# A change to a kernel

A Trainium2 kernel in Tile for eight cores. Each change is traced through the code before it is run; then its result is given, and at the end why.

## The inputs

From the reference program:

~~~python
kernel_name = 'mk_adj_preln_d1_adj_r2_330335'
_drawn_inputs = setup_float32
def setup_float32(seed: int=0):
    np.random.seed(seed)
    _w = jnp.asarray
    def _rec_inputs():
        import jax
        import jax.numpy as jnp
        _gk = jax.random.key(0)
        x = -0.003407 + 1.001 * jax.random.normal(jax.random.fold_in(_gk, 1), (64, 128, 128), jnp.float32)
        _a = jax.random.bernoulli(jax.random.fold_in(_gk, 2), 0.015625, (64, 128, 128))
        _a = jnp.logical_or(_a, jnp.swapaxes(_a, -1, -2))
        _a = jnp.logical_or(_a, jnp.eye(128, dtype=bool))
        _af = _a.astype(jnp.float32)
        _af = _af * jax.random.uniform(jax.random.fold_in(_gk, 3), (64, 128, 128), jnp.float32, 0.05, 1)
        adj = _af
        return (x, adj)
    x, adj = _rec_inputs()
    def _L0_gnn_setup():
        import jax, jax.numpy as jnp
        import numpy as np
        B, S, H, HID = (1, 512, 128, 128)
        LN_EPS = 1e-05
        def _layernorm(y, gamma, beta):
            mu = jnp.mean(y, axis=-1, keepdims=True)
            var = jnp.mean(jnp.square(y - mu), axis=-1, keepdims=True)
            return (y - mu) * jax.lax.rsqrt(var + LN_EPS) * gamma + beta
        key = jax.random.key(0)
        ks = jax.random.split(key, 8)
        x = jax.random.normal(ks[0], (B, S, H), dtype=jnp.float32)
        adj = jax.random.uniform(ks[1], (B, S, S), dtype=jnp.float32)
        W1 = jax.random.normal(ks[2], (2 * H, HID), dtype=jnp.float32) / np.sqrt(2 * H)
        b1 = jnp.zeros((HID,), dtype=jnp.float32)
        W2 = jax.random.normal(ks[3], (HID, HID), dtype=jnp.float32) / np.sqrt(HID)
        b2 = jnp.zeros((HID,), dtype=jnp.float32)
        gamma = jnp.ones((HID,), dtype=jnp.float32)
        beta = jnp.zeros((HID,), dtype=jnp.float32)
        return {'x': x, 'adj': adj, 'W1': W1, 'b1': b1, 'W2': W2, 'b2': b2, 'gamma': gamma, 'beta': beta}
    _L0_gnn_all = _L0_gnn_setup()
    _L0_gnn_in = {k: v for k, v in _L0_gnn_all.items() if k in ('W1', 'b1', 'W2', 'b2', 'gamma', 'beta')}
    del _L0_gnn_all
    return {'x': x, 'adj': adj, 'L0_gnn_W1': _L0_gnn_in['W1'], 'L0_gnn_b1': _L0_gnn_in['b1'], 'L0_gnn_W2': _L0_gnn_in['W2'], 'L0_gnn_b2': _L0_gnn_in['b2'], 'L0_gnn_gamma': _L0_gnn_in['gamma'], 'L0_gnn_beta': _L0_gnn_in['beta']}
def setup_float32(seed=0):
    import zlib
    import numpy as np
    out = dict(_drawn_inputs(seed))
    spreads = {'L0_gnn_b1': (0.0, 0.1),
     'L0_gnn_b2': (0.0, 0.1),
     'L0_gnn_gamma': (1.0, 0.2),
     'L0_gnn_beta': (0.0, 0.1)}
    factors = {}
    for name, (base, spread) in spreads.items():
        noise = np.random.default_rng([zlib.crc32(name.encode()), seed]).standard_normal(out[name].shape)
        drawn = base * np.exp(spread * noise) if base else spread * noise
        out[name] = jnp.asarray(drawn.astype(out[name].dtype))
    for name, factor in factors.items():
        out[name] = (out[name] * factor).astype(out[name].dtype)
    return out
def setup_inputs():
    return {k: jnp.asarray(v).astype(jnp.bfloat16) for k, v in setup_float32(0).items()}
~~~

## The kernel

This version passes the check below. Lines that stand in the diff are not repeated here, as marked.

~~~python
# ... lines 1 to 5 stand in the diff
BF = mybir.dt.bfloat16
F32 = mybir.dt.float32
I32 = mybir.dt.int32
U16 = mybir.dt.uint16
ALU = mybir.AluOpType
ACT = mybir.ActivationFunctionType
AX = mybir.AxisListType
LN_EPS = 1e-5
class Plan:
    SLOTS = {"O": 2, "P": 2, "Y": 2, "W": 1, "V": 1}
    def __init__(self):
# ... lines 17 to 26 stand in the diff
        for n, t in tasks.items():
            for d in t["deps"]:
                if d in tasks:
                    succ[d].append(n)
                else:
                    assert d in self.done, (n, d)
        late = {}
        def latest(n):
            if n not in late:
                t = tasks[n]
                end = min([latest(m) - (0.13 if tasks[m]["eng"] == t["eng"] else 0.2) for m in succ[n]]
                          + [1e3 if t["due"] is None else t["due"]])
                late[n] = end - t["dur"] - t["lag"]
            return late[n]
        for n in tasks:
            latest(n)
        free = dict(start)
        rings = {k: [0.0] * v for k, v in self.SLOTS.items()}
        left, seq = dict(tasks), []
        while left:
            ready = {}
            for n, t in left.items():
# ... lines 49 to 54 stand in the diff
                    at = max(at, rings[t["alloc"]][0])
                for d in t["deps"]:
                    e, f = self.done[d]
                    at = max(at, f + (0.13 if e == t["eng"] else 0.0 if e == "-" else 0.2))
                ready.setdefault(t["eng"], []).append((at, late[n], n))
            best = None
            for eng, c in ready.items():
                first = min(c)[0]
                at, _, n = min((x for x in c if x[0] <= first + 0.12), key=lambda x: x[1])
                if best is None or at < best[0]:
                    best = at, n
            at, n = best
            t = left.pop(n)
            free[t["eng"]] = at + t["dur"]
            self.done[n] = t["eng"], at + t["dur"] + t["lag"]
            if t["alloc"]:
                rings[t["alloc"]].pop(0)
            if t["frees"]:
                rings[t["frees"]].append(at + t["dur"] + 0.2)
            seq.append(t)
        return seq
def input_shard_spec():
    c = ("core_a", "core_b", "hbm")
    return {"x": (c, None, None), "adj": (c, None, None)}
def kernel(tc, ins, outs):
    nc = tc.nc
    x, adj = ins["x"], ins["adj"]
    W1, b1, W2, b2 = ins["L0_gnn_W1"], ins["L0_gnn_b1"], ins["L0_gnn_W2"], ins["L0_gnn_b2"]
    gamma, beta = ins["L0_gnn_gamma"], ins["L0_gnn_beta"]
    out = outs[0]
    NB, T = 8, 6
    V = 16 - T
    BIG = float(1 << 23)
    NORM = [(0, 2), (2, 4), (4, 8)]
    SEND = [(0, 2), (2, 4), (4, 6), (6, 7), (7, 8)]
    with ExitStack() as es:
        const = es.enter_context(tc.sbuf_pool(name="const", bufs=1))
        work = es.enter_context(tc.sbuf_pool(name="work", bufs=4))
        deep = es.enter_context(tc.sbuf_pool(name="deep", bufs=10))
        keep = es.enter_context(tc.sbuf_pool(name="keep", bufs=10))
        dram = es.enter_context(tc.tile_pool(name="dram", bufs=1, space=MemoryType.DRAM))
        psb = es.enter_context(tc.psum_pool(name="psb", bufs=2))
        pso = es.enter_context(tc.psum_pool(name="pso", bufs=2))
        ps1 = es.enter_context(tc.psum_pool(name="ps1", bufs=1))
        def ctile(name, shape, dt):
            return const.tile(shape, dt, name=name)
        x_sb = ctile("x_sb", [128, NB, 128], BF)
        a_sb = ctile("a_sb", [128, NB, 128], BF)
        w1_sb = ctile("w1_sb", [128, 2, 128], BF)
        w2_sb = ctile("w2_sb", [128, 128], BF)
        rows = ctile("rows", [128, 3, 128], BF)
        cols = ctile("cols", [128, 2], BF)
        for n, (lo, hi) in enumerate(NORM):
            nc.sync.dma_start(out=x_sb[:, lo:hi, :], in_=x[lo:hi].rearrange("b i h -> i b h"))
            eng = nc.scalar if n < 2 else nc.sync
            eng.dma_start(out=a_sb[:, lo:hi, :], in_=adj[lo:hi].rearrange("b i j -> i b j"))
            if n == 0:
                nc.sync.dma_start(out=w1_sb[:], in_=W1[:, :].rearrange("(c h) k -> h c k", c=2))
        nc.sync.dma_start(out=w2_sb[:], in_=W2[:, :])
        def iota(t, pattern, base, cm):
            nc.gpsimd.iota(t[:], pattern=pattern, base=base, channel_multiplier=cm,
                           allow_small_or_imprecise_dtypes=True)
        jrow = ctile("jrow", [128, 128], F32)
        iota(jrow, [[-1, 128]], (1 << 23) + 127, 0)
        ident = ctile("ident", [128, 128], BF)
        nc.gpsimd.memset(ident[:], 0.0)
        nc.gpsimd.affine_select(out=ident[:], in_=ident[:], compare_op=ALU.not_equal, fill=1.0,
                                base=0, pattern=[[-1, 128]], channel_multiplier=1)
        jcol = ctile("jcol", [128, 1], F32)
        iota(jcol, [[0, 1]], 127 * 512, -512)
        nc.gpsimd.dma_start(out=rows[:, 0, :], in_=b2[:].partition_broadcast(128))
        nc.gpsimd.dma_start(out=cols[:, 0:1], in_=b1[:].unsqueeze(1))
        nc.gpsimd.dma_start(out=cols[:, 1:2], in_=b2[:].unsqueeze(1))
        for n, v in enumerate((gamma, beta)):
            nc.gpsimd.dma_start(out=rows[:, 1 + n, :], in_=v[:].partition_broadcast(128))
        ecol = ctile("ecol", [128, 1], F32)
        iota(ecol, [[0, 1]], 0, 1)
        vrow = ctile("vrow", [128, V], F32)
        iota(vrow, [[1, V]], 0, 0)
        tri = ctile("tri", [128, 128], BF)
        nc.gpsimd.memset(tri[:], 1.0)
        nc.gpsimd.affine_select(out=tri[:], in_=tri[:], compare_op=ALU.is_ge, fill=0.0,
                                base=0, pattern=[[1, 128]], channel_multiplier=-1)
        fld = ctile("fld", [128, NB, 2, 17], BF)
        nc.gpsimd.memset(fld[:], 0.0)
# ... lines 140 to 145 stand in the diff
        nc.vector.memset(ones[:], 1.0 / 128)
        hT = ctile("hT", [128, NB, 128], BF)
        hh = ctile("hh", [128, NB, 2, 128], BF)
        key = ctile("key", [128, NB, 128], F32)
        key2 = ctile("key2", [128, NB, 128], F32)
        mx = ctile("mx", [128, NB, 16], F32)
# ... lines 152 to 170 stand in the diff
            st = work.tile([128, 4, 6], F32, name="st")
            mv = work.tile([128, 4, 2], F32, name="mv")
            rs = work.tile([128, 2, 4], F32, name="rs")
            xn = work.tile([128, 4, 128], BF, name="xn")
            pT, pH = [None], {}
            def stats():
                for n in range(m):
                    nc.vector.bn_stats(st[:, n, :], x_sb[:, lo + n, :])
                for n in range(m):
# ... lines 180 to 187 stand in the diff
                if g < 1:
                    nc.scalar.activation(xn[:, n, :], x_sb[:, lo + n, :], ACT.Identity,
                                         scale=rs[:, 0, n:n + 1], bias=rs[:, 1, n:n + 1])
                else:
                    nc.gpsimd.tensor_scalar(xn[:, n, :], x_sb[:, lo + n, :], rs[:, 0, n:n + 1],
                                            rs[:, 1, n:n + 1], op0=ALU.mult, op1=ALU.add)
            def turn():
                pT[0] = pso.tile([128, 4, 128], BF, name="pT", tag="O")
                for n in range(m):
                    nc.tensor.transpose(pT[0][:, n, :], xn[:, n, :], ident[:])
            def relu():
                nc.scalar.activation(hT[:, lo:hi, :], pT[0][:, 0:m, :], ACT.Relu)
            def project(q):
                pH[q] = psb.tile([128, 2, 2, 128], F32, name="pH", tag="Y")
                for n in range(2):
                    nc.tensor.matmul(pH[q][:, n], lhsT=hT[:, lo + q + n, :], rhs=w1_sb[:], start=True, stop=True)
            def keep_h(q):
                nc.scalar.activation(hh[:, lo + q:lo + q + 2], pH[q][:], ACT.Copy)
            def keys():
# ... lines 207 to 218 stand in the diff
            add(f"hT{g}", "ACT", 0.04 + 0.11 * m, relu, [f"pT{g}"], frees="O")
# ... lines 220 to 226 stand in the diff
            n = (hi - lo) * T
            jf = work.tile([128, 4 * T], BF, name="jf")
            jT = work.tile([4 * T, 128], BF, name="jT")
            jd = dram.tile([4 * T, 128], BF, name=f"jd{lo}")
            pJ = [None]
            def pack():
                nc.vector.tensor_copy(jf[:, 0:n].rearrange("p (b t) -> p b t", t=T), fld[:, lo:hi, 0, 0:T])
            def turn():
                pJ[0] = pso.tile([128, 128], BF, name="pJ", tag="O")
                nc.tensor.transpose(pJ[0][0:n, :], jf[:, 0:n], ident[:])
            def take():
                nc.scalar.activation(jT[0:n, :], pJ[0][0:n, :], ACT.Copy)
            def put():
                nc.sync.dma_start(out=jd[0:n, :], in_=jT[0:n, :])
            def spread(b):
                units[b].jb = keep.tile([128, T, 128], BF, name="jB")
                nc.sync.dma_start(out=units[b].jb[:].rearrange("p t i -> p (t i)"),
                                  in_=jd[(b - lo) * T:(b - lo + 1) * T, :]
                                  .rearrange("t i -> (t i)").partition_broadcast(128))
            add(f"jf{lo}", "DVE", 0.07, pack, [f"keys{group[lo]}"])
            add(f"pJ{lo}", "PE", 0.11, turn, [f"jf{lo}"], alloc="O")
            add(f"jT{lo}", "ACT", 0.16, take, [f"pJ{lo}"], frees="O")
            add(f"jd{lo}", "SP", 0.4, put, [f"jT{lo}"], lag=1.6)
            for b in range(lo, hi):
                add(f"jB{b}", "SP", 0.6, lambda b=b: spread(b), [f"jd{lo}"], lag=1.9)
        w2c = ctile("w2c", [128, 128], BF)
        w2g = ctile("w2g", [128, 129], BF)
        nc.gpsimd.memset(w2g[:, 128:129], 0.0)
        b2g = ctile("b2g", [128, 128], F32)
# ... lines 256 to 271 stand in the diff
        add("fold", "Pool", 1.4, fold, ["w2c", "gb"])
        def cuts(n):
# ... lines 274 to 281 stand in the diff
                self.jb = pso.tile([128, 8, 128], BF, name="pA", tag="O")
                for t in range(self.n):
                    nc.tensor.transpose(self.jb[:, t, :], self.jcols(t).to_broadcast([128, 128]), ident[:])
            def onehot(self):
                n = self.n
                self.P = deep.tile([128, 8, 128], BF, name="P")
                nc.vector.tensor_scalar(self.P[:, 0:n, :], self.jb[:, 0:n, :], jcol[:], None, op0=ALU.is_equal)
            def pre(self, q):
                lo, hi = cuts(self.n)[q]
                self.pP[q] = psb.tile([128, 4, 128], F32, name="pP", tag="P")
                self.pre_mm(self.pP[q], self.P, lo, hi)
            def relu(self, q):
                lo, hi = cuts(self.n)[q]
                if q == 0:
                    self.h = deep.tile([128, 8, 128], BF, name="h")
                    self.sq = deep.tile([128, 8, 128], BF, name="sq")
                nc.scalar.activation(self.h[:, lo:hi, :], self.pP[q][:, 0:hi - lo, :], ACT.Relu, bias=b1c[:])
            def y(self, q):
                lo, hi = cuts(self.n)[q]
                self.pY[q] = psb.tile([128, 4, 128], F32, name="pY", tag="Y")
                nc.tensor.matmul(self.pY[q][:, 0:hi - lo, :], lhsT=w2c[:], rhs=self.h[:, lo:hi, :],
                                 start=True, stop=True)
            def square(self, q):
                lo, hi = cuts(self.n)[q]
                nc.scalar.activation(self.sq[:, lo:hi, :], self.pY[q][:, 0:hi - lo, :], ACT.Square, bias=b2c[:])
            def var(self):
                self.pV = ps1.tile([128, 8], F32, name="pV", tag="V")
                for t in range(self.n):
                    nc.tensor.matmul(self.pV[:, t:t + 1], lhsT=self.sq[:, t, :], rhs=ones[:],
                                     start=True, stop=True)
# ... lines 312 to 325 stand in the diff
                    nc.tensor.transpose(self.pW[:, t, :], self.w[:, t:t + 1].to_broadcast([128, 128]), ident[:])
            def weighted(self):
                n = self.n
                self.wh = deep.tile([128, 8, 128], BF, name="wh")
                nc.vector.tensor_tensor(self.wh[:, 0:n, :], self.pW[:, 0:n, :], self.h[:, 0:n, :], op=ALU.mult)
        E = ctile("E", [128, NB, 128], BF)
        ET = ctile("ET", [128, NB, 128], BF)
        Y2 = ctile("Y2", [128, NB, 130], BF)
        sel = ctile("sel", [128, 4, NB, V], F32)
        F = ctile("F", [128, NB, 2, V + 1], F32)
        rk = ctile("rk", [128, NB], F32)
# ... lines 337 to 354 stand in the diff
                ps["E"] = pso.tile([128, 4, 128], F32, name="pE", tag="O")
                for n, b in enumerate(range(lo, hi)):
                    nc.tensor.matmul(ps["E"][:, n, :], lhsT=c2[:, b:b + 1].to_broadcast([128, 128]), rhs=tri[:],
                                     start=True, stop=True)
            def steps():
                nc.vector.tensor_scalar(H[:, sl, 1:129], ps["E"][:], ecol[:], None, op0=ALU.is_le)
            def before():
                ps["o"] = pso.tile([128, 4], F32, name="pO2", tag="O")
                nc.tensor.matmul(ps["o"][:], lhsT=tri[:], rhs=c2[:, sl], start=True, stop=True)
            def first():
                nc.vector.tensor_tensor(fld[:, sl, 0, 16], ps["o"][:], c2[:, sl], op=ALU.subtract)
            def rows_of():
                nc.vector.tensor_tensor(ET[:, sl], H[:, sl, 0:128], H[:, sl, 1:129], op=ALU.subtract)
            def turn():
                ps["T"] = pso.tile([128, 4, 128], BF, name="pE2", tag="O")
                for n, b in enumerate(range(lo, hi)):
                    nc.tensor.transpose(ps["T"][:, n, :], ET[:, b, :], ident[:])
            def take():
                nc.scalar.activation(E[:, sl], ps["T"][:], ACT.Copy)
            def fetch():
                ps["F"] = pso.tile([128, 4, 2, V + 1], F32, name="pF", tag="O")
                for n, b in enumerate(range(lo, hi)):
                    nc.tensor.matmul(ps["F"][:, n], lhsT=E[:, b, :], rhs=fld[:, b, :, T:17], start=True, stop=True)
            def take_f():
# ... lines 379 to 395 stand in the diff
            add(f"o2{k}", "DVE", 0.07, first, [f"pO2{k}"], frees="O")
# ... lines 397 to 409 stand in the diff
                                 rhs=hT[:, b, :].unsqueeze(1).to_broadcast([128, hi - lo, 128]),
                                 start=True, stop=False)
                nc.tensor.matmul(pP[:, 0:hi - lo, :], lhsT=hh[:, b, 1, :], rhs=P[:, lo:hi, :],
                                 start=False, stop=True)
            return Unit(T, lambda t: jr(b, t), pre, adjs[:, b, 0:T])
        def edge_unit(lo, hi):
            def pre(pP, P, t0, t1):
                for t in range(t0, t1):
                    nc.tensor.matmul(pP[:, t - t0, :], lhsT=hh[:, lo + t, 0, :], rhs=E[:, lo + t, :],
                                     start=True, stop=False)
                    nc.tensor.matmul(pP[:, t - t0, :], lhsT=hh[:, lo + t, 1, :], rhs=P[:, t, :],
                                     start=False, stop=True)
            return Unit(hi - lo, lambda t: jv[:, lo + t:lo + t + 1], pre, av[:, lo:hi])
        mine = ctile("mine", [128, NB, 128], BF)
        def stage(name, u, jdep, hdeps, adep):
            n = u.n
            f = n / 6
            if jdep.startswith("jB"):
                add(f"hot{name}", "DVE", 0.33, u.onehot, [jdep])
            else:
                add(f"A{name}", "PE", 0.5 * f, u.A, [jdep], alloc="O")
                add(f"hot{name}", "DVE", 0.53 * f + 0.04, u.onehot, [f"A{name}"], frees="O")
            for q in (0, 1):
                add(f"pre{name}_{q}", "PE", 0.45 * f, lambda q=q: u.pre(q), [f"hot{name}"] + hdeps, alloc="P")
                add(f"relu{name}_{q}", "ACT", 0.15 + 0.31 * f, lambda q=q: u.relu(q), [f"pre{name}_{q}", "b1c"],
                    frees="P")
                add(f"y{name}_{q}", "PE", 0.22 * f, lambda q=q: u.y(q), [f"relu{name}_{q}", "w2c"], alloc="Y")
                add(f"sq{name}_{q}", "ACT", 0.15 + 0.31 * f, lambda q=q: u.square(q), [f"y{name}_{q}", "b2c"],
# ... lines 438 to 444 stand in the diff
        units = {b: slot_unit(b) for b in range(NB)}
        units["a"], units["b"] = edge_unit(0, 4), edge_unit(4, 8)
        for g in range(len(NORM)):
            norm(g)
# ... lines 449 to 462 stand in the diff
            u = units[name]
            stage(name, u, f"ent{lo}", [f"E{lo}"] + [hsrc[b] for b in range(lo, lo + 4)], f"av{lo}")
            def project(u=u):
                u.pY2 = pso.tile([128, 4, 128], F32, name="pY2", tag="O")
                for t in range(4):
                    nc.tensor.matmul(u.pY2[:, t, :], lhsT=u.wh[:, t, :], rhs=w2g[:, 0:128], start=True, stop=True)
            add(f"yw{name}", "DVE", 0.07,
                lambda u=u, lo=lo: nc.vector.tensor_copy(Y2[:, lo:lo + 4, 128], u.w[:, 0:4]), [f"weigh{name}"])
            add(f"pY2{name}", "PE", 0.35, project, [f"wh{name}", "fold"], alloc="O")
# ... lines 472 to 499 stand in the diff
            for arm in tc.SwitchCoreId([mybir.EngineType.Pool]):
                rank = arm.logical % 8
                if rank:
                    dst = logical_to_physical_core_id(arm.logical - rank, arm.node_id_4, trn_type="TRN2")
                    pa = PhysicalAddress.from_phys(dst)
                    cc.remote_dma(every[:, rank, lo:hi, :], mine[:, lo:hi, :],
                                  remote_sem=cc.sems[n], pid=pa.pnc, routing_id=pa.rid,
                                  dma_engine_mask=get_dma_mask_from_physical(arm.pa.phys, dst))
                else:
                    if n == 0:
                        cc.wait_entry_barrier(synchronizes=[every[:]])
                    inc = 0
                    for lg in range(1, 8):
                        src = logical_to_physical_core_id(arm.logical + lg, arm.node_id_4, trn_type="TRN2")
                        inc += get_dma_mask_from_physical(src, arm.pa.phys).bit_count()
                    cc.wait_inc(cc.sems[n], inc, acquire=[every[:, :, lo:hi, :]])
            nc.sync.dma_start(out=out_v[:, 0, lo:hi, :], in_=mine[:, lo:hi, :])
            for b in range(lo, hi):
                nc.sync.dma_start(out=out_v[:, 1:8, b, :], in_=every[:, 1:8, b, :])
        for n, (lo, hi) in enumerate(SEND):
            add(f"send{n}", "Pool", 0.7, lambda n=n: send(n),
                [f"mine{b}" for b in range(lo, hi)] + ([f"send{n - 1}"] if n else [f"clear{r}" for r in range(1, 8)]),
                due=33 + 2 * hi)
# ... lines 523 to 531 stand in the diff
~~~

## The check

Each version is built for the chip and then run in the instruction-level simulator with its race detector on. The run must end, and the outputs must be finite and agree with the reference within bounds. A version can fail by a data race, a semaphore race, a deadlock, NaN or inf, wrong values, a read of memory that it has not written, or a refusal by the build. The simulator fills memory that was never written with NaN and refuses most reads of bytes that still belong to an earlier tile. Tile gives a tile its slot at its first write; tiles of one tag take their slots in the order in which the code first writes them, while other ready work may be reordered; a deadlock over slots is found when the kernel is built.

## Change 1, to the kernel above

~~~diff
--- before.py
+++ after.py
@@ -1,5 +1,5 @@
 from contextlib import ExitStack
-from concourse import mybir
+from concourse import bass, mybir
 from concourse.bass import MemoryType
 from concourse.libnrt import PhysicalAddress
 from concourse.replica_groups import get_dma_mask_from_physical, logical_to_physical_core_id
@@ -17,10 +17,11 @@
         self.tasks, self.done = {}, {}
     def given(self, name, at):
         self.done[name] = ("-", at)
-    def add(self, name, eng, dur, fn, deps=(), alloc=None, frees=None, lag=0.0, due=None):
+    def add(self, name, eng, dur, fn, deps=(), alloc=None, frees=None, lag=0.0, due=None,
+            quiet=None):
         assert name not in self.tasks, name
         self.tasks[name] = dict(name=name, eng=eng, dur=dur, fn=fn, deps=list(deps), alloc=alloc, frees=frees,
-                                lag=lag, due=due)
+                                lag=lag, due=due, quiet=quiet)
     def order(self, start):
         tasks = self.tasks
         succ = {n: [] for n in tasks}
@@ -49,6 +50,10 @@
                 if any(d in left for d in t["deps"]):
                     continue
                 at = free[t["eng"]]
+                if t["quiet"]:
+                    if len(rings[t["quiet"]]) < self.SLOTS[t["quiet"]]:
+                        continue
+                    at = max(at, *rings[t["quiet"]])
                 if t["alloc"]:
                     if not rings[t["alloc"]]:
                         continue
@@ -140,6 +145,10 @@
         H = ctile("H", [128, NB, 129], BF)
         nc.gpsimd.memset(H[:, :, 0:1], 1.0)
         every = ctile("every", [128, 8, NB, 128], BF)
+        last = ctile("last", [128, 1], BF)
+        nc.gpsimd.memset(last[:], 0.0)
+        nc.gpsimd.affine_select(out=last[:], in_=last[:], compare_op=ALU.not_equal, fill=-1.0,
+                                base=-127, pattern=[[0, 1]], channel_multiplier=1)
         eps = ctile("eps", [128, 1], F32)
         nc.vector.memset(eps[:], LN_EPS)
         ones = ctile("ones", [128, 1], BF)
@@ -152,19 +161,29 @@
         sh = ctile("sh", [128, NB, 16], I32)
         sh16 = sh[:].bitcast(U16).rearrange("p b (t c) -> p b t c", c=2)
         adjs = sh[:].bitcast(BF).rearrange("p b (t c) -> p b t c", c=2)[:, :, :, 1]
-        sa = ctile("sa", [128, NB], F32)
-        xp = ctile("xp", [128, NB, 128], F32)
+        sa = ctile("sa", [128, NB], BF)
+        saT = ctile("saT", [NB, 128], BF)
+        betas = ctile("betas", [NB, NB, 128], BF)
+        nz = ctile("nz", [128, NB, 128], BF)
+        over = ctile("over", [128, NB], BF)
+        flag = ctile("flag", [1, 2], F32)
+        flag_i = ctile("flag_i", [1, 1], I32)
         def jr(b, t):
             return fld[:, b, 0, t:t + 1]
-        def fields(sl, ss):
-            nc.vector.tensor_scalar(sh[:, sl, ss], mx[:, sl, ss].bitcast(I32), 9, None,
-                                    op0=ALU.logical_shift_left)
-            nc.vector.tensor_copy(fld[:, sl, 0, ss], sh16[:, sl, ss, 0])
         plan = Plan()
         add = plan.add
         for name, at in dict(x0=11.05, a0=11.6, w1=11.95, a1=12.5, x1=12.85, x2=13.7, a2=14.45, w2=14.6,
                              rb=13.0, cols=13.3, gb=14.8).items():
             plan.given(name, at)
+        def fields(name, sl, ss, deps):
+            m = (sl.stop - sl.start) * 0.005
+            def shift():
+                nc.vector.tensor_scalar(sh[:, sl, ss], mx[:, sl, ss].bitcast(I32), 9, None,
+                                        op0=ALU.logical_shift_left)
+            def place():
+                nc.vector.tensor_copy(fld[:, sl, 0, ss], sh16[:, sl, ss, 0])
+            add(f"sh{name}", "DVE", 0.07 + m, shift, deps)
+            add(f"keys{name}", "DVE", 0.07 + m, place, [f"sh{name}"])
         def norm(g):
             lo, hi = NORM[g]
             m = hi - lo
@@ -180,8 +199,9 @@
                     nc.vector.bn_aggr(mv[:, n, :], st[:, n, :])
             def root():
                 nc.scalar.activation(rs[:, 0, 0:m], mv[:, 0:m, 1], ACT.Sqrt, bias=eps[:])
+            def inverse():
+                nc.vector.reciprocal(rs[:, 0, 0:m], rs[:, 0, 0:m])
             def scale():
-                nc.vector.reciprocal(rs[:, 0, 0:m], rs[:, 0, 0:m])
                 nc.vector.scalar_tensor_tensor(rs[:, 1, 0:m], mv[:, 0:m, 0], -1.0, rs[:, 0, 0:m],
                                                op0=ALU.mult, op1=ALU.mult)
             def apply(n):
@@ -207,12 +227,10 @@
                 nc.vector.scalar_tensor_tensor(key[:, lo:hi, :], a_sb[:, lo:hi, :].bitcast(U16), 128.0,
                                                jrow[:].unsqueeze(1).to_broadcast([128, m, 128]),
                                                op0=ALU.mult, op1=ALU.add)
-                for b in range(lo, hi):
-                    nc.vector.max(mx[:, b, 0:8], key[:, b, :])
-                fields(slice(lo, hi), slice(0, 8))
             add(f"stats{g}", "DVE", 0.28 * m, stats, [f"x{g}"])
             add(f"root{g}", "ACT", 0.19, root, [f"stats{g}"])
-            add(f"scale{g}", "DVE", 0.28, scale, [f"root{g}"])
+            add(f"inv{g}", "DVE", 0.08, inverse, [f"root{g}"])
+            add(f"scale{g}", "DVE", 0.07, scale, [f"inv{g}"])
             for n in range(m):
                 add(f"xn{g}_{n}", "ACT" if g < 1 else "Pool", 0.39, lambda n=n: apply(n), [f"scale{g}"])
             add(f"pT{g}", "PE", 0.1 * m, turn, [f"xn{g}_{n}" for n in range(m)], alloc="O")
@@ -220,7 +238,13 @@
             for q in range(0, m, 2):
                 add(f"pH{lo + q}", "PE", 0.4, lambda q=q: project(q), [f"hT{g}", "w1"], alloc="Y")
                 add(f"hh{lo + q}", "ACT", 0.48, lambda q=q: keep_h(q), [f"pH{lo + q}"], frees="Y")
-            add(f"keys{g}", "DVE", 0.5 + 0.35 * m, keys, [f"a{g}"])
+            add(f"key{g}", "DVE", 0.07 + 0.133 * m, keys, [f"a{g}"])
+            for b in range(lo, hi):
+                add(f"max{b}", "DVE", 0.203, lambda b=b: nc.vector.max(mx[:, b, 0:8], key[:, b, :]), [f"key{g}"])
+            fields(f"{g}", slice(lo, hi), slice(0, 8), [f"max{b}" for b in range(lo, hi)])
+            def nonzero():
+                nc.gpsimd.tensor_scalar(nz[:, lo:hi, :], a_sb[:, lo:hi, :].bitcast(U16), 0.0, None, op0=ALU.is_gt)
+            add(f"nz{g}", "Pool", 0.42 * m, nonzero, [f"a{g}"])
         group = {b: g for g, (lo, hi) in enumerate(NORM) for b in range(lo, hi)}
         hsrc = {b: f"hh{b - b % 2}" for b in range(NB)}
         def indices(lo, hi):
@@ -256,16 +280,16 @@
         b1c = ctile("b1c", [128, 1], F32)
         b2c = ctile("b2c", [128, 1], F32)
         m2 = ctile("m2", [128, 2], F32)
-        def weights():
-            nc.vector.reduce_sum(m2[:, 0:1], w2_sb[:], axis=AX.X)
-            nc.vector.reduce_sum(m2[:, 1:2], rows[:, 0, :], axis=AX.X)
-            nc.vector.tensor_scalar(m2[:], m2[:], 1.0 / 128, None, op0=ALU.mult)
-            nc.vector.tensor_scalar(w2c[:], w2_sb[:], m2[:, 0:1], None, op0=ALU.subtract)
+        add("m0", "DVE", 0.2, lambda: nc.vector.reduce_sum(m2[:, 0:1], w2_sb[:], axis=AX.X), ["w2"])
+        add("m1", "DVE", 0.2, lambda: nc.vector.reduce_sum(m2[:, 1:2], rows[:, 0, :], axis=AX.X), ["rb"])
+        add("m2", "DVE", 0.07, lambda: nc.vector.tensor_scalar(m2[:], m2[:], 1.0 / 128, None, op0=ALU.mult),
+            ["m0", "m1"])
+        add("w2c", "DVE", 0.16, lambda: nc.vector.tensor_scalar(w2c[:], w2_sb[:], m2[:, 0:1], None,
+                                                                op0=ALU.subtract), ["m2"])
         def fold():
             nc.gpsimd.tensor_tensor(w2g[:, 0:128], w2c[:], rows[:, 1, :], op=ALU.mult)
             nc.gpsimd.tensor_scalar(b2g[:], rows[:, 0, :], m2[:, 1:2], None, op0=ALU.subtract)
             nc.gpsimd.tensor_tensor(b2g[:], b2g[:], rows[:, 1, :], op=ALU.mult)
-        add("w2c", "DVE", 0.95, weights, ["w2", "rb"])
         add("b1c", "Pool", 0.12, lambda: nc.gpsimd.tensor_copy(b1c[:], cols[:, 0:1]), ["cols"])
         add("b2c", "Pool", 0.26, lambda: nc.gpsimd.tensor_scalar(b2c[:], cols[:, 1:2], m2[:, 1:2], None,
                                                                  op0=ALU.subtract), ["w2c", "cols"])
@@ -274,8 +298,8 @@
             m = (n + 1) // 2
             return [(0, m), (m, n)]
         class Unit:
-            def __init__(self, n, jcols, pre, aw, sw=None):
-                self.n, self.jcols, self.pre_mm, self.aw, self.sw = n, jcols, pre, aw, sw
+            def __init__(self, n, jcols, pre, aw):
+                self.n, self.jcols, self.pre_mm, self.aw = n, jcols, pre, aw
                 self.jb = None
                 self.pP, self.pY = [None, None], [None, None]
             def A(self):
@@ -312,14 +336,12 @@
             def std(self):
                 self.sd = deep.tile([128, 8], F32, name="sd")
                 nc.scalar.activation(self.sd[:, 0:self.n], self.pV[:, 0:self.n], ACT.Sqrt, bias=eps[:])
+            def inverse(self):
+                nc.vector.reciprocal(self.sd[:, 0:self.n], self.sd[:, 0:self.n])
             def weigh(self):
-                n, sd = self.n, self.sd
-                if self.sw is None:
-                    self.sw = keep.tile([128, 1], F32, name="sw")
+                n = self.n
                 self.w = deep.tile([128, 8], BF, name="w")
-                nc.vector.reciprocal(sd[:, 0:n], sd[:, 0:n])
-                nc.vector.scalar_tensor_tensor(self.w[:, 0:n], self.aw, 1.0, sd[:, 0:n], op0=ALU.mult,
-                                               op1=ALU.mult, accum_out=self.sw[:])
+                nc.vector.tensor_tensor(self.w[:, 0:n], self.aw, self.sd[:, 0:n], op=ALU.mult)
             def spread(self):
                 self.pW = ps1.tile([128, 8, 128], BF, name="pW", tag="W")
                 for t in range(self.n):
@@ -337,18 +359,15 @@
         av = ctile("av", [128, NB], F32)
         jv = ctile("jv", [128, NB], BF)
         c2 = ctile("c2", [128, NB], BF)
-        def second(b):
-            nc.vector.match_replace(key2[:, b, :], mx[:, b, 0:8], key[:, b, :], 0.0)
-            nc.vector.max(mx[:, b, 8:16], key2[:, b, :])
         def edges(sl):
             lo, hi = sl.start, sl.stop
             m = hi - lo
             ps = {}
+            def valid():
+                nc.vector.tensor_scalar(sel[:, 0, sl], mx[:, sl, T:16], BIG + 128, None, op0=ALU.is_ge)
             def counts():
-                nc.vector.tensor_scalar(sel[:, 0, sl], mx[:, sl, T:16], BIG + 128, None, op0=ALU.is_ge)
                 with nc.allow_low_precision("integers below 17"):
                     nc.vector.reduce_sum(c2[:, sl], sel[:, 0, sl], axis=AX.X)
-                fields(sl, slice(8, 16))
             def values():
                 nc.scalar.activation(fld[:, sl, 1, T:16], adjs[:, sl, T:16], ACT.Copy)
             def prefix():
@@ -379,17 +398,24 @@
                 nc.scalar.activation(F[:, sl], ps["F"][:], ACT.Copy)
             def entries():
                 nc.vector.tensor_scalar(rk[:, sl], F[:, sl, 0, V], -1.0, ecol[:], op0=ALU.mult, op1=ALU.add)
+            def places():
                 nc.vector.tensor_tensor(sel[:, 1, sl], vrow[:].unsqueeze(1).to_broadcast([128, m, V]),
                                         rk[:, sl].unsqueeze(2).to_broadcast([128, m, V]), op=ALU.is_equal)
+            def columns():
                 nc.vector.tensor_tensor(sel[:, 2, sl], sel[:, 1, sl], F[:, sl, 0, 0:V], op=ALU.mult)
+            def column():
                 with nc.allow_low_precision("7-bit integers, times 512"):
                     nc.vector.reduce_sum(jv[:, sl], sel[:, 2, sl], axis=AX.X)
             def values_of():
                 nc.vector.tensor_tensor(sel[:, 3, sl], sel[:, 1, sl], F[:, sl, 1, 0:V], op=ALU.mult)
+            def value():
                 nc.vector.reduce_sum(av[:, sl], sel[:, 3, sl], axis=AX.X)
             k = lo
-            add(f"cnt{k}", "DVE", 0.6, counts, [f"sec{b}" for b in range(lo, hi)])
-            add(f"val{k}", "ACT", 0.16, values, [f"cnt{k}"])
+            secs = [f"sec{b}" for b in range(lo, hi)]
+            add(f"ok{k}", "DVE", 0.1, valid, secs)
+            add(f"cnt{k}", "DVE", 0.12, counts, [f"ok{k}"])
+            fields(f"_{k}", sl, slice(8, 16), secs)
+            add(f"val{k}", "ACT", 0.16, values, [f"sh_{k}", f"sh{group[hi - 1]}"])
             add(f"pE{k}", "PE", 0.4, prefix, [f"cnt{k}"], alloc="O")
             add(f"H{k}", "DVE", 0.66, steps, [f"pE{k}"], frees="O")
             add(f"pO2{k}", "PE", 0.05, before, [f"cnt{k}"], alloc="O")
@@ -397,13 +423,14 @@
             add(f"ET{k}", "DVE", 0.34, rows_of, [f"H{k}"])
             add(f"pE2{k}", "PE", 0.4, turn, [f"ET{k}"], alloc="O")
             add(f"E{k}", "ACT", 0.48, take, [f"pE2{k}"], frees="O")
-            add(f"pF{k}", "PE", 0.1, fetch, [f"E{k}", f"val{k}", f"o2{k}"], alloc="O")
+            add(f"pF{k}", "PE", 0.1, fetch, [f"E{k}", f"val{k}", f"o2{k}", f"keys_{k}"], alloc="O")
             add(f"F{k}", "ACT", 0.13, take_f, [f"pF{k}"], frees="O")
-            add(f"ent{k}", "DVE", 0.85, entries, [f"F{k}"])
-            add(f"av{k}", "DVE", 0.35, values_of, [f"ent{k}"])
-        def residual(b):
-            nc.gpsimd.tensor_scalar(xp[:, b, :], rows[:, 2, :], sa[:, b:b + 1], None, op0=ALU.mult)
-            nc.gpsimd.tensor_tensor(xp[:, b, :], xp[:, b, :], x_sb[:, b, :], op=ALU.add)
+            add(f"rk{k}", "DVE", 0.13, entries, [f"F{k}"])
+            add(f"pl{k}", "DVE", 0.11, places, [f"rk{k}"])
+            add(f"js{k}", "DVE", 0.11, columns, [f"pl{k}"])
+            add(f"ent{k}", "DVE", 0.11, column, [f"js{k}"])
+            add(f"as{k}", "DVE", 0.11, values_of, [f"pl{k}"])
+            add(f"av{k}", "DVE", 0.11, value, [f"as{k}"])
         def slot_unit(b):
             def pre(pP, P, lo, hi):
                 nc.tensor.matmul(pP[:, 0:hi - lo, :], lhsT=w1_sb[:, 0, :],
@@ -438,7 +465,8 @@
                     frees="Y")
             add(f"var{name}", "PE", 0.1, u.var, [f"sq{name}_0", f"sq{name}_1"], alloc="V")
             add(f"std{name}", "ACT", 0.15, u.std, [f"var{name}"], frees="V")
-            add(f"weigh{name}", "DVE", 0.31, u.weigh, [f"std{name}", adep])
+            add(f"sdi{name}", "DVE", 0.09, u.inverse, [f"std{name}"])
+            add(f"weigh{name}", "DVE", 0.07, u.weigh, [f"sdi{name}", adep])
             add(f"pW{name}", "PE", 0.45 * f, u.spread, [f"weigh{name}"], alloc="W")
             add(f"wh{name}", "DVE", 0.1 + 0.37 * f, u.weighted, [f"pW{name}"], frees="W")
         out_v = out[:, :, :].rearrange("(r b) i l -> i r b l", r=8)
@@ -449,14 +477,29 @@
         indices(2, 4)
         indices(4, 8)
         for b in range(NB):
-            add(f"sec{b}", "DVE", 0.53, lambda b=b: second(b), [f"keys{group[b]}"])
+            add(f"rep{b}", "DVE", 0.203,
+                lambda b=b: nc.vector.match_replace(key2[:, b, :], mx[:, b, 0:8], key[:, b, :], 0.0), [f"max{b}"])
+            add(f"sec{b}", "DVE", 0.203, lambda b=b: nc.vector.max(mx[:, b, 8:16], key2[:, b, :]), [f"rep{b}"])
         edges(slice(0, 4))
         edges(slice(4, 8))
-        add("sa", "DVE", 0.2, lambda: nc.vector.reduce_sum(sa[:], adjs[:, :, :], axis=AX.X), ["cnt0", "cnt4"])
+        def row_sums():
+            with nc.allow_low_precision("the factor of beta, rounded as adj is"):
+                nc.vector.reduce_sum(sa[:], adjs[:, :, :], axis=AX.X)
+        ps_s = [None]
+        def turn_s():
+            ps_s[0] = pso.tile([128, 128], BF, name="pS", tag="O")
+            nc.tensor.transpose(ps_s[0][0:NB, :], sa[:], ident[:])
+        def beta_blocks():
+            nc.gpsimd.affine_select(out=betas[:], in_=rows[0:NB, 2, :].unsqueeze(1).to_broadcast([NB, NB, 128]),
+                                    compare_op=ALU.is_equal, fill=0.0, base=0, pattern=[[-1, NB], [0, 128]],
+                                    channel_multiplier=1)
+        add("sa", "DVE", 0.2, row_sums, ["sh0", "sh1", "sh2", "sh_0", "sh_4"])
+        add("pS", "PE", 0.1, turn_s, ["sa"], alloc="O")
+        add("saT", "ACT", 0.16, lambda: nc.scalar.activation(saT[:], ps_s[0][0:NB, :], ACT.Copy), ["pS"], frees="O")
+        add("betas", "Pool", 2.0, beta_blocks, ["gb"], due=30)
         for r in range(1, 8):
             add(f"clear{r}", "Pool", 0.43, lambda r=r: nc.gpsimd.memset(every[:, r].bitcast(I32), 0), due=30)
         for b in range(NB):
-            add(f"xp{b}", "Pool", 0.95, lambda b=b: residual(b), ["sa", "gb"])
             stage(b, units[b], f"jB{b}" if b >= 2 else f"keys{group[b]}", [f"hT{group[b]}", hsrc[b]],
                   f"keys{group[b]}")
         for name, lo in (("a", 0), ("b", 4)):
@@ -472,28 +515,114 @@
             add(f"Y2{name}", "ACT", 0.48,
                 lambda u=u, lo=lo: nc.scalar.activation(Y2[:, lo:lo + 4, 0:128], u.pY2[:], ACT.Copy),
                 [f"pY2{name}"], frees="O")
+        ps_f = [None]
+        def tally():
+            ps_f[0] = pso.tile([128, 2, NB], F32, name="pFl", tag="O")
+            nc.tensor.matmul(ps_f[0][0:1, 0], lhsT=ones[:], rhs=over[:], start=True, stop=True)
+            nc.tensor.matmul(ps_f[0][0:1, 1], lhsT=last[:], rhs=H[:, :, 128], start=True, stop=True)
+        def halve(n):
+            nc.gpsimd.tensor_tensor(nz[:, :, 0:n], nz[:, :, 0:n], nz[:, :, n:2 * n], op=ALU.add)
+        for n in (64, 32, 16, 8, 4, 2, 1):
+            add(f"half{n}", "Pool", 0.1 + 0.023 * n, lambda n=n: halve(n),
+                [f"half{2 * n}"] if n < 64 else [f"nz{g}" for g in range(len(NORM))])
+        add("over", "Pool", 0.2, lambda: nc.gpsimd.tensor_scalar(over[:], nz[:, :, 0], 17.0, None, op0=ALU.is_ge),
+            ["half1"])
+        add("tally", "PE", 0.1, tally, ["over", "H0", "H4"], alloc="O")
+        add("flag", "DVE", 0.07, lambda: nc.vector.tensor_reduce(flag[:, 0:1], ps_f[0][0:1], axis=AX.XY, op=ALU.add),
+            ["tally"], frees="O")
+        add("flag_i", "DVE", 0.07, lambda: nc.vector.tensor_scalar(flag_i[:], flag[:, 0:1], 128.0, 128.0 * NB,
+                                                                   op0=ALU.mult, op1=ALU.add), ["flag"])
+        add("branch", "PE", 0.5, None, ["flag_i", "hh0", "hh2", "hh4", "hh6", "fold", "saT", "betas", "ET0", "ET4"],
+            quiet="O")
+        def long_way():
+            def one(name, shape, dt):
+                return const.tile(shape, dt, name=name)
+            k1, k2 = one("k1", [128, 128], F32), one("k2", [128, 128], F32)
+            top, shf = one("top", [128, 8], F32), one("shf", [128, 8], I32)
+            shf16 = shf[:].bitcast(U16).rearrange("p (t c) -> p t c", c=2)
+            shfa = shf[:].bitcast(BF).rearrange("p (t c) -> p t c", c=2)
+            hT1, hj1 = one("hT1", [128, 128], BF), one("hj1", [128, 128], BF)
+            jr1, P1 = one("jr1", [128, 8], BF), one("P1", [128, 8, 128], BF)
+            wt, wb = one("wt", [128, 2, 8], F32), one("wb", [128, 8], BF)
+            sums, sd1 = one("sums", [128, 2], F32), one("sd1", [128, 8], F32)
+            h1, s1, g1 = (one(n, [128, 8, 128], BF) for n in ("h1", "s1", "g1"))
+            acc = one("acc", [128, 128], F32)
+            index = one("index", [128, 16, 8], F32)
+            masks = one("masks", [128, 2, 16, 8], F32)
+            iota(index, [[8, 16], [1, 8]], 0, 0)
+            nc.gpsimd.tensor_scalar(masks[:, 0], index[:], float(T), None, op0=ALU.is_ge)
+            nc.gpsimd.tensor_scalar(masks[:, 1], index[:], 16.0, None, op0=ALU.is_ge)
+            def bank(dt, *shape):
+                return pso.tile([128, *shape], dt, name="pL", tag="O")
+            with tc.For_i(0, NB) as b:
+                one_b = bass.ds(b, 1)
+                nc.vector.tensor_copy(k1[:].unsqueeze(1), key[:, one_b, :])
+                nc.vector.tensor_copy(top[:].unsqueeze(1), mx[:, one_b, 0:8])
+                nc.vector.tensor_copy(hT1[:].unsqueeze(1), hT[:, one_b, :])
+                nc.vector.tensor_copy(hj1[:].unsqueeze(1), hh[:, one_b, 1, :])
+                nc.vector.tensor_copy(acc[:].unsqueeze(1), x_sb[:, one_b, :])
+                with tc.For_i(0, 16) as r:
+                    one_r = bass.ds(r, 1)
+                    nc.vector.tensor_scalar(shf[:], top[:].bitcast(I32), 9, None, op0=ALU.logical_shift_left)
+                    nc.vector.tensor_copy(jr1[:], shf16[:, :, 0])
+                    for m in (0, 1):
+                        nc.vector.tensor_tensor(wt[:, m, :].unsqueeze(1), shfa[:, :, 1].unsqueeze(1),
+                                                masks[:, m, one_r, :], op=ALU.mult)
+                    pA = bank(BF, 8, 128)
+                    for t in range(8):
+                        nc.tensor.transpose(pA[:, t, :], jr1[:, t:t + 1].to_broadcast([128, 128]), ident[:])
+                    nc.vector.tensor_scalar(P1[:], pA[:], jcol[:], None, op0=ALU.is_equal)
+                    for q in (0, 4):
+                        pP = bank(F32, 4, 128)
+                        nc.tensor.matmul(pP[:], lhsT=w1_sb[:, 0, :],
+                                         rhs=hT1[:].unsqueeze(1).to_broadcast([128, 4, 128]), start=True, stop=False)
+                        nc.tensor.matmul(pP[:], lhsT=hj1[:], rhs=P1[:, q:q + 4, :], start=False, stop=True)
+                        nc.scalar.activation(h1[:, q:q + 4, :], pP[:], ACT.Relu, bias=b1c[:])
+                        pY = bank(F32, 4, 128)
+                        nc.tensor.matmul(pY[:], lhsT=w2c[:], rhs=h1[:, q:q + 4, :], start=True, stop=True)
+                        nc.scalar.activation(s1[:, q:q + 4, :], pY[:], ACT.Square, bias=b2c[:])
+                    pV = bank(F32, 8)
+                    for t in range(8):
+                        nc.tensor.matmul(pV[:, t:t + 1], lhsT=s1[:, t, :], rhs=ones[:], start=True, stop=True)
+                    nc.scalar.activation(sd1[:], pV[:], ACT.Sqrt, bias=eps[:])
+                    nc.vector.reciprocal(sd1[:], sd1[:])
+                    nc.vector.tensor_tensor(wt[:, 0, :], wt[:, 0, :], sd1[:], op=ALU.mult)
+                    nc.vector.tensor_copy(wb[:], wt[:, 0, :])
+                    nc.vector.reduce_sum(sums[:], wt[:], axis=AX.X)
+                    pW = bank(BF, 8, 128)
+                    for t in range(8):
+                        nc.tensor.transpose(pW[:, t, :], wb[:, t:t + 1].to_broadcast([128, 128]), ident[:])
+                    nc.vector.tensor_tensor(g1[:], pW[:], h1[:], op=ALU.mult)
+                    pO = bank(F32, 128)
+                    for t in range(8):
+                        nc.tensor.matmul(pO[:], lhsT=g1[:, t, :], rhs=w2g[:, 0:128], start=(t == 0), stop=(t == 7))
+                    nc.vector.tensor_tensor(acc[:], acc[:], pO[:], op=ALU.add)
+                    nc.vector.scalar_tensor_tensor(acc[:], b2g[:], sums[:, 0:1], acc[:], op0=ALU.mult, op1=ALU.add)
+                    nc.vector.scalar_tensor_tensor(acc[:], rows[:, 2, :], sums[:, 1:2], acc[:], op0=ALU.mult,
+                                                   op1=ALU.add)
+                    nc.vector.match_replace(k2[:], top[:], k1[:], 0.0)
+                    nc.vector.max(top[:], k2[:])
+                    nc.vector.tensor_copy(k1[:], k2[:])
+                nc.vector.tensor_copy(x_sb[:, one_b, :], acc[:].unsqueeze(1))
+            nc.vector.memset(ET[:], 0.0)
         for b in range(NB):
             u = units[b]
             e = "ab"[b // 4]
-            def fold3(u=u):
-                u.whs = keep.tile([128, 3, 128], BF, name="whs")
-                nc.gpsimd.tensor_tensor(u.whs[:], u.wh[:, 0:3, :], u.wh[:, 3:6, :], op=ALU.add)
             def gather(u=u, b=b):
                 u.pO = pso.tile([128, 129], F32, name="pO", tag="O")
                 nc.tensor.matmul(u.pO[:], lhsT=ET[:, b, :], rhs=Y2[:, b, 0:129], start=True, stop=False)
-                for t in range(3):
-                    nc.tensor.matmul(u.pO[:], lhsT=u.whs[:, t, :], rhs=w2g[:], start=False, stop=(t == 2))
+                nc.tensor.matmul(u.pO[:, 0:128], lhsT=saT[:], rhs=betas[:, b, :], start=False, stop=False)
+                nc.tensor.matmul(u.pO[:, 0:128], lhsT=ident[:], rhs=x_sb[:, b, :], start=False, stop=False)
+                for t in range(T):
+                    nc.tensor.matmul(u.pO[:, 128:129], lhsT=ident[:], rhs=u.w[:, t:t + 1], start=False, stop=False)
+                for t in range(T):
+                    nc.tensor.matmul(u.pO[:], lhsT=u.wh[:, t, :], rhs=w2g[:], start=False, stop=(t == T - 1))
             def finish(u=u, b=b):
-                u.t0 = keep.tile([128, 128], F32, name="t0")
-                s1 = keep.tile([128, 1], F32, name="s1")
-                nc.vector.tensor_tensor(s1[:], u.sw[:], u.pO[:, 128:129], op=ALU.add)
-                nc.vector.scalar_tensor_tensor(u.t0[:], b2g[:], s1[:], u.pO[:, 0:128], op0=ALU.mult, op1=ALU.add)
-            add(f"whs{b}", "Pool", 0.86, fold3, [f"wh{b}"])
-            add(f"pO{b}", "PE", 0.35, gather, [f"whs{b}", f"Y2{e}", f"yw{e}", "fold"], alloc="O")
-            add(f"fin{b}", "DVE", 0.47, finish, [f"pO{b}"], frees="O")
-            add(f"mine{b}", "Pool", 0.41,
-                lambda u=u, b=b: nc.gpsimd.tensor_tensor(mine[:, b, :], u.t0[:], xp[:, b, :], op=ALU.add),
-                [f"fin{b}", f"xp{b}"])
+                nc.vector.scalar_tensor_tensor(mine[:, b, :], b2g[:], u.pO[:, 128:129], u.pO[:, 0:128],
+                                               op0=ALU.mult, op1=ALU.add)
+            add(f"pO{b}", "PE", 0.7, gather, [f"wh{b}", f"Y2{e}", f"yw{e}", "fold", "saT", "betas", "branch"],
+                alloc="O")
+            add(f"mine{b}", "DVE", 0.27, finish, [f"pO{b}"], frees="O")
         cc = None
         def send(n):
             lo, hi = SEND[n]
@@ -523,9 +652,12 @@
         E_ = mybir.EngineType
         es.enter_context(tc.manual_schedule(engines={E_.DVE, E_.PE, E_.Activation, E_.Pool}))
         seq = plan.order(dict(DVE=11.0, ACT=11.6, PE=9.0, Pool=13.2, SP=11.8))
-        cut = [t["name"] for t in seq].index("pO0")
+        cut = [t["name"] for t in seq].index("branch")
         for t in seq[:cut]:
             t["fn"]()
+        way = nc.values_load(flag_i[0:1, 0:1])
+        with tc.If(way > 0):
+            long_way()
         with tc.collective(replica_groups=[list(range(8))], shared_outs=[every[:]], sems=len(SEND)) as cc:
-            for t in seq[cut:]:
+            for t in seq[cut + 1:]:
                 t["fn"]()
~~~

### Trace

1. Hunks, in order.
   - `bass` import; `add` gains `quiet`; `order` delays a `quiet` task until all slots of that ring are free.
   - New `last` [128,1].
   - `sa` becomes BF. New `saT`, `betas`, `nz`, `over`, `flag`, `flag_i`; `xp` goes.
   - `fields` becomes two tasks, `sh*` and `keys*`.
   - `inverse` leaves `scale`; `keys` splits into `key`, `max`, `keys`; `nz` is added on Pool.
   - `weights` splits into `m0`, `m1`, `m2`, `w2c`.
   - `Unit` loses `sw`; `weigh` becomes a plain multiply.
   - `edges` splits into small tasks; `residual` goes.
   - `sec` splits into `rep` and `sec`; `pS` (tag O), `saT`, `betas` are new.
   - `tally`, `flag`, `branch`, `long_way` are new; `gather` and `finish` are rewritten.
   - The tail emits up to `branch`, then `values_load`, `tc.If`, then the rest.

2. Planner. `branch` is skipped when `len(rings["O"]) < 2`. Can this leave `best` as None? `pO*` depends on `branch`, so it cannot hold a slot. Every other printed O allocator has a freer (`pS`/`saT`, `tally`/`flag`, `pF`/`F`), which needs no `branch`. Once those run, the ring holds two entries and `branch` is eligible. `fn=None` is never called: `seq[:cut]` stops before it and `seq[cut+1:]` starts after it. No stall here.

3. Names. `key0`, `keys0`, `sh0`, `sh_0`, `keys_0`, `m2`, `mine0`, `max0` are distinct. `half64` depends on `nz0..2`, `half32` on `half64`, down to `half1`, all added. The removed `xp`, `whs` and `fin` have no printed reader left; `mine{b}` now comes from `finish`.

4. Splits and emission order. Tile follows access history in emission order, so a missing planner dependency can emit a read before its write. `val0` reads `adjs[:, 0:4, 6:16]`, so slots 6 and 7 of blocks 0 and 1, written by `sh0`. Its dependencies are `sh_0` and `sh{group[3]}` = `sh1`. `sh0` is not among them. Can `val0` come first?

5. `sh0` is ready about 0.13 after `max1`, near 12.6 on the plan's clock. `val0` needs `sh_0`, hence all of `sec0..3`, hence `key1` (a1 at 12.5), `max2`, `max3` and four `rep`/`sec` pairs of 0.406, so it stands above 15. `sh0` has less urgent rivals too, and dependent DVE tasks start 0.13 after their predecessor while the choice window is 0.12, so gaps open: after the last `sec`, `ok0` and `sh_0` lie outside the window of an already free task. In such a gap `sh0` competes by `late`; it precedes `stats2`, whose results are due later. `val0` itself is 0.2 behind `sh_0`. Emission of `sh0` first is very likely, not written down as a dependency. This stays a residual risk.

6. The same question for `pF0`: it reads `fld` slots 6 and 7, written by `keys0` and `keys1`, and names only `keys_0`. It also sits behind `cnt`, `pE`, `H`, `ET`, `pE2` and `E`, more than two units later, with DVE gaps during PE and ACT work. `sa` names all five `sh*` tasks, so it is whole.

7. `sa` path. `row_sums` sits under `allow_low_precision`. `pS[0:8,:]` is the transpose of [128,8] BF into BF; `saT` copies 8 partitions. `betas[p,b,:]` keeps beta where p-b=0 and is 0 elsewhere. The matmul with K=8 gives sa[i,b]*beta: b=0 uses row 0, b=3 row 3, b=7 row 7. BF rounding of `sa` is at most a relative 2^-8 of one term, small against a bf16 output.

8. Gather. `pO` is [128,129] F32, 516 bytes, one bank. The first matmul has `start=True` over all 129 columns. As the Trainium skill's PSUM page states, a first matmul clears the bank's written bits and sets those of its columns; later ones without it add. All following ranges (0:128, 128:129, 0:129) lie within those columns. Column 128 gets ET@Y2[:,128] plus six `u.w` columns through `ident`; `w2g[:,128]` is 0, so `wh` adds nothing there. The old sum `sw + pO[:,128]` is reproduced. The six `wh` tiles unsummed equal the old three pair sums. `x_sb` through `ident` is exact.

9. `finish`: in0 `b2g` is SBUF, in1 is PSUM, the scalar pointer is PSUM. Are two PSUM tensors read? The skill's PSUM page limits VectorE to one tensor input from PSUM and says pointer scalars do not count, so it is legal. `mine` then has one writer per block, read by `send`.

10. Slot lifetimes. `w`, `wh`, `h`, `P` are in `deep` with 10 buffers for 10 units, so late reads of `u.w` and `u.wh` stay valid. PSUM: P 2, Y 2, O 2, W 1, V 1 = 8 banks; `pS`, `pFl`, `pL` use tag O, each at most 2 KiB. `long_way` adds roughly 12 KiB of SBUF; `every` is 16 KiB and `deep` about 80 KiB, so the pools stay well below the limit.

11. Flag. `nz` counts are at most 128, exact in BF. `over` marks counts of 17 or more. `last` is -1 at partition 127. `H[127,b,128]` is 1 when the block's edges number at most 127. With none over, flag = 0 - 8, and 128*(-8)+1024 = 0. The two `start=True` matmuls use disjoint columns of one bank and neither accumulates afterwards, so clearing bits loses no data. Is `H` complete? `tally` names `H0` and `H4`. `over` follows `half1`.

12. Is the branch taken? Rows average about five nonzeros; 17 is rare, and the previous version already held only 16 slots per row and passed. So the body is skipped, but it must build.

13. `long_way` shapes. `key[:, one_b, :]` and `k1.unsqueeze(1)` are [128,1,128]; `hh[:, one_b, 1, :]` likewise; `masks[:, m, one_r, :]` is [128,1,8] against `wt[:, m].unsqueeze(1)`. GpSimd ops touch only SBUF. Masks skip slots below T=6, which `wh` covers, and below 16 for beta, which `saT` covers. `acc` is written before its read. Eight O tiles per trip through 2 slots, each consumed before the next but one. `branch` names `hh*`, `fold`, `ET*`, so all operands exist, and no O tile is live at entry.

14. Control flow. `values_load` reads `flag_i` after its DVE write through Tile's tracking. The collective opens after the If on every core, and nothing inside touches its semaphores. Whether manual scheduling accepts loops nested in an If is not shown; `SwitchCoreId` only shows some control flow in use.

15. Weighing. No certain fault appears. The riskiest access is `val0` reading `sh` without naming `sh0`; the planned time gap and the 0.12 window make order safe in all likelihood. Next comes the build of the conditional body. A pass is the forecast; if `val0` came first it would be a read of unwritten memory.

Verdict before the run: it passes the check (chance of passing: 70 in 100).

### Result

The version read memory that it had not written, or went out of bounds.

~~~text
concourse.bass_interp.WorkerFailure: Worker process crashed during simulation: 1 (exit code 1), 2 (exit code 1), 3 (exit code 1), 4 (exit code 1), 5 (exit code 1), 6 (exit code 1), 7 (exit code 1), 8 (exit code 1)
Worker 1 raised RuntimeError: Attempt to read data for sbuf tensor sh_171 (id: 29) accessed memory that's partially uninitialized
(The other workers' errors are in this exception's `raised`, and on stderr.)
~~~

## Trying a fix

Step 4 found it: tensor `sh` is partially unwritten when `val0` reads it, because `sh0` is no dependency. Step 6's `pF0` and `keys0`, `keys1` show the same slip. Both tasks must name every group covered. `branch` likewise omits `b1c` and `b2c`, which `long_way` reads.

~~~diff
--- before.py
+++ after.py
@@ -416,5 +416,6 @@
             add(f"cnt{k}", "DVE", 0.12, counts, [f"ok{k}"])
             fields(f"_{k}", sl, slice(8, 16), secs)
-            add(f"val{k}", "ACT", 0.16, values, [f"sh_{k}", f"sh{group[hi - 1]}"])
+            gs = sorted({group[b] for b in range(lo, hi)})
+            add(f"val{k}", "ACT", 0.16, values, [f"sh_{k}"] + [f"sh{g}" for g in gs])
             add(f"pE{k}", "PE", 0.4, prefix, [f"cnt{k}"], alloc="O")
             add(f"H{k}", "DVE", 0.66, steps, [f"pE{k}"], frees="O")
@@ -424,5 +425,6 @@
             add(f"pE2{k}", "PE", 0.4, turn, [f"ET{k}"], alloc="O")
             add(f"E{k}", "ACT", 0.48, take, [f"pE2{k}"], frees="O")
-            add(f"pF{k}", "PE", 0.1, fetch, [f"E{k}", f"val{k}", f"o2{k}", f"keys_{k}"], alloc="O")
+            add(f"pF{k}", "PE", 0.1, fetch, [f"E{k}", f"val{k}", f"o2{k}", f"keys_{k}"] + [f"keys{g}" for g in gs],
+                alloc="O")
             add(f"F{k}", "ACT", 0.13, take_f, [f"pF{k}"], frees="O")
             add(f"rk{k}", "DVE", 0.13, entries, [f"F{k}"])
@@ -533,5 +535,6 @@
         add("flag_i", "DVE", 0.07, lambda: nc.vector.tensor_scalar(flag_i[:], flag[:, 0:1], 128.0, 128.0 * NB,
                                                                    op0=ALU.mult, op1=ALU.add), ["flag"])
-        add("branch", "PE", 0.5, None, ["flag_i", "hh0", "hh2", "hh4", "hh6", "fold", "saT", "betas", "ET0", "ET4"],
+        add("branch", "PE", 0.5, None, ["flag_i", "hh0", "hh2", "hh4", "hh6", "fold", "saT", "betas", "ET0", "ET4",
+                                        "b1c", "b2c"],
             quiet="O")
         def long_way():
~~~

Every writer of the `sh` and `fld` slots that `val*` and `pF*` read is now emitted first, so Tile sees each read after its write. No tile or PSUM slot is added and no dependency cycle arises. The planned order shifts, and the conditional, the new gather and the sends after it have not yet been seen to run to the end; a second fault may be hidden there. A pass is still more likely. Chance of passing: 77 in 100.

The patched version passed the check.

The pass confirms that the read of unwritten `sh` bytes is gone; the patched version was not run on a chip. The patch cures the fault and keeps the whole split, giving up only the planner's freedom to place these tasks early. The three hunks ran together, so the added `keys*` dependencies of `pF*` and the `b1c` and `b2c` of `branch` are sound by the code but not proven needed by the run.

## Why change 1 failed

Tile takes dependencies from emission order, so a read that `Plan.order` emits before its write does not wait for that write; on a chip `val0` would copy stale SBUF bytes into `fld` (not run).

Before the change one `keys` task did the maxima and both steps of `fields`, and each `sec` task named it. Naming the `sec` tasks through `cnt` therefore implied every shift. Now `sec` reaches back through `rep` only to `max`, and that cover is gone.

The trace in hindsight. Step 4 found the very place, "`sh0` is not among them", and step 5 closed it with "Emission of `sh0` first is very likely" from an estimated clock. Nothing in `order` ages a waiting task: among tasks within 0.12 of the first, the smallest `late` wins. In the printed dependencies `sh0` feeds only `keys0` and `sa`; `keys0` reaches only stages 0 and 1 (`indices` starts at block 2), and those need not be urgent beside the edge chain that `sh_0` feeds. Neither `sh1` nor `sh_0` depends on `sh0`.

The claim that it "precedes `stats2`, whose results are due later" was never computed.

Step 6 likewise leans on time for `pF0`. There a wrong order would have read the zeros that `fld` was set to, which no check for unwritten memory can see; the patched version lists those writers too. Step 15 saw the missing edge as the riskiest access and still forecast a pass, although the order of the two tasks had not been worked out from `late` and nothing else forced it.

Step 13 is false where it says of `branch` "so all operands exist": `long_way` also reads `b1c` and `b2c`, and no task that `branch` named depends on them. The message does not report this slip; the patch closes it as well.

To carry over. When one task is split in a planner that reorders before emission, map each reader's slice to every writer task and require each in its dependency chain; a slice spanning blocks 0 to 3 needs every group in it, not only the last block's.
